# A change to a kernel

A Trainium2 kernel in raw Bass. Each change is traced through the code before it is run; then its result is given, and at the end why.

## The inputs

From the reference program:

~~~python
kernel_name = 'mk_gnn_resnorm_d2_gnn_r32_375d34'
~~~

The reference program's inputs, by name, type and shape:

~~~text
x: float32 [3125, 256]
src: int32 [53125]
dst: int32 [53125]
edge_weight: float32 [53125]
L0_gnn_W_self: float32 [3, 256, 256]
L0_gnn_W_neigh: float32 [3, 256, 256]
L0_gnn_bias: float32 [3, 256]
~~~

## The kernel

This version passes the check below. Parts that the changes do not touch are left out, as marked.

~~~python
from contextlib import ExitStack
import concourse.bass as bass
from concourse import mybir
ALU = mybir.AluOpType
ACT = mybir.ActivationFunctionType
# ... lines 6 to 11 stand in the diff
E = 53125
LAYERS = 3
NP = 125
NT = N // NP
G5 = 5
NG = N // G5
GT = NG // NT
WIN = 128
ROWS = E // NP
KT = D // 128
LO = 2048.0
CHUNKS = (7, 6, 6, 6)
CW = max(CHUNKS)
STARTS = [sum(CHUNKS[:c]) for c in range(len(CHUNKS))]
BANKS = (4, 3, 3, 3, 3, 3, 3, 3)
BANK_STARTS = [sum(BANKS[:u]) for u in range(len(BANKS))]
# ... lines 28 to 36 stand in the diff
EPS = 1e-5
MAGIC = 12582912.0
HI_MAX = 60000.0
SLOTS = 3
def before(v, period, slots):
    if v >= slots:
        return v - slots
    last = (period - 1) - ((period - 1 - v) % slots)
    return last - period
def after(engine, sem, count):
    if isinstance(count, int) and count <= 0:
        return
    engine.wait_ge(sem, count)
# ... lines 50 to 65 left out
def build(nc, x, pairs, dst, heads, ew, w_self, w_neigh, bias, bias_cols, out, feat_t, g_feat, g_matrix):
    with ExitStack() as ctx:
# ... lines 68 to 77 left out
        hot_mem = sb("hot", [128, 4 * NP * CW], F16)
        hot = hot_mem[:, :].rearrange("p (r s n) -> p r s n", r=2, s=2)
# ... lines 80 to 84 left out
        ident = sb("ident", [128, 128], F32)
# ... lines 86 to 89 left out
        rest_t = sb("rest", [128, 2 * D], F32)
        h_sb = sb("h", [NP, 2, D], F32)
        rest = rest_t[0:NP, :].rearrange("p (r f) -> p r f", r=2)
# ... lines 93 to 96 left out
        small = sb("small", [NP, 64], F32)
        general = sb("general", [1, 1], I32)
        ramp = early[:, 0:NP * CW].rearrange("p (v n) -> p v n", n=CW)
        key_src = early[:, NP * CW:NP * CW + NG]
        key_dst = early[:, NP * CW + NG:NP * CW + 2 * NG]
# ... lines 102 to 104 left out
        w1 = late[:, 0:KT * D].rearrange("p (k n) -> p k n", k=KT)
        bias_row = late[0:NP, KT * D:KT * D + D]
        ramp_d = late[:, 768:768 + D]
# ... lines 108 to 123 left out
        x_turned = area(11072, G5, KT * NP, counts_mem_wide[:, :].bitcast(F32))
        rest_all = area(12352, NT, D)
        lo_scale = tmp[:, 18752:18752 + D]
        work = hot_mem[:, :].bitcast(F32)
# ... lines 128 to 136 stand in the diff
        agg = [ps(f"agg{q}", [128, 512]) for q in range(3)]
        own = [ps(f"own{q}", [128, 512]) for q in range(2)]
        turn = [ps(f"turn{q}", [128, 512]) for q in range(2)]
        mix = ps("mix", [128, 512])
        built = [turn[1], mix]
        msg = [own[1], agg[0], own[0], agg[1]]
        rows_in, heads_in = sem("rows_in"), sem("heads_in")
        found_in, win_in, win_w_in = sem("found_in"), sem("win_in"), sem("win_w_in")
        bias_in, bias_row_in, wn_in, ws_in = sem("bias_in"), sem("bias_row_in"), sem("wn_in"), sem("ws_in")
        feat_loaded = [sem(f"feat_loaded{q}") for q in range(G5)]
        x_turned_stored = [sem(f"x_turned_stored{q}") for q in range(G5)]
# ... lines 148 to 152 left out
        dve_step, keys_ok, keys_turned, act_step = sem("dve_step"), sem("keys_ok"), sem("keys_turned"), sem("act_step")
        keys_kept = sem("keys_kept")
        hot_ok, summed, kept = sem("hot_ok"), sem("summed"), sem("kept")
        xt_kept, feat_read = sem("xt_kept"), sem("feat_read")
        msg_ok, hi_ok, rest_ok, lo_ok = sem("msg_ok"), sem("hi_ok"), sem("rest_ok"), sem("lo_ok")
        range_seen = sem("range_seen")
        agg_ok, h_ok = sem("agg_ok"), sem("h_ok")
        h_turned, ht_kept = sem("h_turned"), sem("ht_kept")
        late_ok, edges_ok, edges_turned, factor_ok, scattered, w1_ok = (
            sem("late_ok"), sem("edges_ok"), sem("edges_turned"), sem("factor_ok"), sem("scattered"), sem("w1_ok"))
        xb_ok, var_ok, root_ok, mixed, out_ok = (
            sem("xb_ok"), sem("var_ok"), sem("root_ok"), sem("mixed"), sem("out_ok"))
# ... lines 165 to 167 left out
        var2_ok, root2_ok, res_ok = sem("var2_ok"), sem("root2_ok"), sem("res_ok")
        x_tiles = x.rearrange("(r p b) f -> r p b f", r=G5, p=NP)
        out_tiles = out.rearrange("(r p b) f -> r p b f", r=G5, p=NP)
        self_w = w_self.rearrange("l (k p) n -> l p k n", p=128)
        neigh_w = w_neigh.rearrange("l (k p) n -> l p k n", p=128)
        def wide_slot(q):
            return feat_in[:, q, :] if q < SLOTS else feat_out[:, (2, 0)[q - SLOTS], :]
        def halves(slot):
            return slot[:, 0:KT * NP].rearrange("p (k n) -> p k n", k=KT)
        def out_slot(q):
            return feat_out[:, q, 0:KT * NP].rearrange("p (k n) -> p k n", k=KT)
        per_row = [len([b for b in range(G5) if b % SLOTS == q]) for q in range(SLOTS)]
        def nth(n, j, b):
# ... lines 181 to 219 left out
        def _(sp):
            sp.dma_start(heads_i, heads.rearrange("(a r) -> a r", a=1).broadcast_to([NP, ROWS])
                         ).then_inc(heads_in, 16)
# ... lines 223 to 234 stand in the diff
                        for q in range(G5 if j == 0 else 0):
                            sp.wait_ge(x_turned_stored[q], 16 * G5)
                    elif n % 2 == 0:
                        for q in range(SLOTS):
                            sp.wait_ge(feat_stored[q], 16 * per_row[q] * (G5 * (layer - 1) + j + 1))
                    for b in range(G5):
                        q, slot = b % SLOTS, feat_in[:, b % SLOTS, :]
                        if n % 2 == 0:
                            q, slot = b, wide_slot(b)
                            if j > 0:
                                sp.wait_ge(feat_read, NT * n + G5 * (j - 1) + b + 1)
                            elif b < SLOTS:
                                sp.wait_ge(feat_read, NT * n + before(b, G5, SLOTS) + 1)
                            else:
                                out_q = (2, 0)[b - SLOTS]
                                sp.wait_ge(feat_stored[out_q], 16 * per_row[out_q] * G5 * layer)
                        elif j == 0 and b < SLOTS:
                            sp.wait_ge(feat_read, NT * n - G5 + b + 1)
                        else:
                            sp.wait_ge(feat_read, NT * n + G5 * j + before(b, G5, SLOTS) + 1)
                        sp.dma_start(slot[:, 0:KT * NP], feat_t[layer, G5 * j + b]).then_inc(feat_loaded[q], 16)
                        if n == 5:
                            if j == 0 and b < SLOTS:
                                sp.wait_ge(feat_read, NT * n)
                                sp.wait_ge(feat_stored[b], 16 * per_row[b] * G5 * (LAYERS - 1))
# ... lines 260 to 264 left out
            for layer in range(LAYERS):
                if layer:
                    load_features(layer, 2 * layer)
                    sp.wait_ge(feat_read, 2 * NT * layer)
                    sp.dma_start(ws[:, :, :], self_w[layer]).then_inc(ws_in, 16)
                load_features(layer, 2 * layer + 1)
                if layer + 1 < LAYERS:
                    sp.wait_ge(feat_read if layer else msg_ok, NT * (2 * layer + 1))
                    sp.dma_start(wn[:, :, :], neigh_w[layer + 1]).then_inc(wn_in, 16)
        @block.gpsimd
        def _(pool):
            nc.gpsimd.memset(ident[:, :], 0.0).then_inc(pool_step, 1)
# ... lines 277 to 300 left out
            def see_tile(layer, j, b):
                at = 2 * (NT * layer + G5 * j + b)
                pool.wait_ge(hi_ok, NT * layer + G5 * j + b + 1)
                pool.wait_ge(range_seen, at + 2)
                tile = messages[:, G5 * j + b, 0:D]
                nc.gpsimd.tensor_tensor(square[:, :], tile, tile, ALU.mult).then_inc(range_seen, 1)
                pool.wait_ge(range_seen, at + 3)
                nc.gpsimd.tensor_tensor(squares[:, :], squares[:, :], square[:, :], ALU.add).then_inc(range_seen, 1)
# ... lines 309 to 313 left out
            nc.gpsimd.memset(lo_scale, LO).then_inc(pool_step, 1)
            pool.wait_ge(pool_step, 2)
            def low(j):
                for b in range(G5):
                    pool.wait_ge(rest_ok, G5 * j + b + 1)
                    nc.gpsimd.tensor_tensor(messages[:, G5 * j + b, D:2 * D], rest_all[:, G5 * j + b, :], lo_scale,
                                            ALU.mult).then_inc(lo_ok, 1)
            rows(pool, low)
            see_range(0)
            pool.wait_ge(hot_ok, NC_ROW * G5)
# ... lines 324 to 327 left out
            pool.dma_start(bias_row, bias[LAYERS - 1:LAYERS, :].broadcast_to([NP, D])).then_inc(bias_row_in, 16)
            see_range(1)
            pool.wait_ge(bias_row_in, 16)
            def store_out(j, b):
                j, b = (j - 1, b + G5) if b < 0 else (j, b)
                pool.wait_ge(res_ok, G5 * j + b + 1)
                pool.dma_start(out_tiles[j, :, b, :], res_sb[:, b % 2, :]).then_inc(out_stored[b % 2], 16)
            def add_bias(j):
                for b in range(G5):
                    q = b % SLOTS
# ... lines 338 to 347 stand in the diff
            nc.gpsimd.memset(square[:, :], 0.0).then_inc(special_done, 1)
            def general_path():
                nc.gpsimd.iota(g_ramp, pattern=[[1, N]], base=0, channel_multiplier=0,
# ... lines 351 to 377 left out
        def _(pe):
            pe.wait_ge(constants, 3)
            pe.wait_ge(wn_in, 16)
            def first_messages(j):
                def message(j, b):
                    j, b = (j - 1, b + G5) if b < 0 else (j, b)
                    pe.wait_ge(xt_kept, G5 * j + b + 1)
                    after(pe, rest_ok, G5 * j + before(b, G5, 4) + 1)
                    for k in range(KT):
                        ins = nc.tensor.matmul(msg[b % 4][0:NP, 0:D], halves(x_turned[:, b, :])[:, k, :],
                                               wn[:, k, :], start=(k == 0), stop=(k == KT - 1))
                    ins.then_inc(msg_ok, 1)
                for b in range(G5):
                    pe.wait_ge(feat_loaded[b], 16 * loaded(0, j, b))
                    after(pe, xt_kept, G5 * j + before(b, G5, 2) + 1)
                    for k in range(KT):
                        ins = nc.tensor.transpose(turn[b % 2][:, k * NP:(k + 1) * NP],
                                                  wide_slot(b)[0:NP, k * 128:(k + 1) * 128],
                                                  ident[0:NP, 0:NP])
                    ins.then_inc(feat_read, 1)
# ... lines 398 to 406 left out
            pe.wait_ge(xt_kept, NT)
            for bank, keys in ((own, vc), (turn, vd)):
                for t in range(5):
                    to = bank[t // 4][:, WIN * (t % 4):WIN * (t % 4) + NP]
                    ins = nc.tensor.transpose(to, keys[:, t, :], ident[0:NP, 0:NP])
            ins.then_inc(keys_turned, 1)
            pe.wait_ge(keys_kept, 4)
            def count(j, b, g):
                k = max(k for k in range(NB_TILE) if BANK_STARTS[k] <= g)
                u, at = b * NB_TILE + k, (g - BANK_STARTS[k]) * NP
                if g in STARTS:
                    pe.wait_ge(hot_ok, NC_ROW * j + b * len(CHUNKS) + STARTS.index(g) + 1)
# ... lines 419 to 423 left out
                ins = nc.tensor.matmul(built[u % 2][0:NP, at:at + NP], one[0], one[1],
                                       start=True, stop=True)
                if at == (BANKS[k] - 1) * NP:
                    ins.then_inc(summed, 1)
            for b in range(G5):
                for g in range(GT):
                    count(0, b, g)
            def turn_h(layer, j, b):
                t = NT * layer + G5 * j + b
                pe.wait_ge(h_ok, t + 1)
                after(pe, ht_kept, t)
                for k in range(KT):
                    ins = nc.tensor.transpose(turn[0][:, k * NP:(k + 1) * NP],
                                              h_sb[:, b % G5 % 2, k * 128:(k + 1) * 128], ident[0:NP, 0:NP])
                ins.then_inc(h_turned, 1)
            def aggregate(layer):
                n = 2 * layer + 1
                def mix_h(j, b):
                    t = G5 * j + b
                    pe.wait_ge(ht_kept, 2 * NT + t + 1)
                    after(pe, out_ok, t)
                    for k in range(KT):
                        ins = nc.tensor.matmul(mix[0:NP, 0:D], ut_sb[:, b % G5 % 2, k, :], w1[:, k, :],
                                               start=(k == 0), stop=(k == KT - 1))
                    ins.then_inc(mixed, 1)
                def turn_edges():
                    pe.wait_ge(edges_ok, 1)
                    for q, window in enumerate((win_w, win_s, win_j)):
                        ins = nc.tensor.transpose(turn[1][:, q * GW:(q + 1) * GW], window[0:GW, :],
                                                  ident[0:GW, 0:GW])
# ... lines 454 to 462 stand in the diff
                        tile = NT * layer + G5 * j + b
                        lagged = not (isinstance(j, int) and j == 0 and b == 0)
                        read, base = (own_read, 0) if layer == 2 else (h_ok, NT * layer)
                        after(pe, read, base + G5 * j + before(b, G5, 3) + 1)
                        if build:
                            pe.wait_ge(kept, NB_ROW * (j + 1))
                        g = 0
                        for q in range(NT):
                            if not lagged and q in (0, 4):
                                pe.wait_ge(lo_ok, NT * (layer + 1) - (3 if q == 0 else 0))
                            ins = nc.tensor.matmul(agg[b % 3][0:NP, :], counts[:, G5 * q + b, bass.ds(j * NP, NP)],
                                                   messages[:, q, :], start=(q == 0), stop=(q == NT - 1))
                            if q == NT - 1:
                                ins.then_inc(agg_ok, 1)
                            if q == 6:
                                pe.wait_ge(feat_loaded[b % SLOTS], 16 * loaded(n, j, b))
                                after(pe, read, base + G5 * j + before(b, G5, 2) + 1)
                                for k in range(KT):
# ... lines 481 to 497 stand in the diff
                if layer == 0:
                    row(0, build=True)
                    with pe.Fori(1, G5 - 1) as j:
                        row(j, build=True)
                    pe.wait_ge(kept, NB_ROW * G5)
                    row(G5 - 1)
                elif layer == 1:
                    row(0)
                    with pe.Fori(1, 3) as j:
                        row(j)
                    row(3, edges=True, scattering=True)
                    row(4, scattering=True)
# ... lines 510 to 515 stand in the diff
                    turn_h(2, G5, -1)
                    mix_h(G5, -1)
            def messages_of(layer):
                n = 2 * layer
                pe.wait_ge(wn_in, 16 * (layer + 1))
                def row(j):
                    first = isinstance(j, int) and j == 0
                    for b in range(G5):
                        if first and b == 0:
                            pe.wait_ge(h_ok, NT * layer - 1)
                        if first and b == 2:
                            turn_h(layer - 1, G5, -1)
                        pe.wait_ge(feat_loaded[b], 16 * loaded(n, j, b))
                        after(pe, rest_ok, NT * layer + G5 * j + before(b, G5, 4) + 1)
                        for k in range(KT):
                            ins = nc.tensor.matmul(msg[b % 4][0:NP, 0:D], halves(wide_slot(b))[:, k, :],
                                                   wn[:, k, :], start=(k == 0), stop=(k == KT - 1))
                        ins.then_inc(feat_read, 1)
                rows(pe, row)
            aggregate(0)
# ... lines 536 to 542 stand in the diff
                with pe.Fori(0, ROWS) as r:
                    pe.wait_ge(g_key_ok, r + 1)
                    nc.tensor.transpose(turn[0][0:NP, 0:NP], g_keys, ident[0:NP, 0:NP]).then_inc(g_keys_t, 1)
                pe.wait_ge(g_in, 32)
                banks = agg + own + turn + [mix]
                for layer in range(LAYERS):
                    with pe.Fori(0, ROWS) as r:
# ... lines 550 to 557 left out
                    with pe.Fori(0, NT) as t:
                        at = t + (NT * layer + 1)
                        pe.wait_ge(g_tile_in, at * 32)
                        pe.wait_ge(g_mean_ok, at)
                        for q, side in enumerate((g_h, g_mean)):
                            for k in range(KT):
                                ins = nc.tensor.transpose(agg[0][:, (2 * q + k) * NP:(2 * q + k + 1) * NP],
                                                          side[:, k * 128:(k + 1) * 128], ident[0:NP, 0:NP])
                        ins.then_inc(g_turned, 1)
                        pe.wait_ge(g_kept, at if layer < 2 else t * 2 + (2 * NT + 1))
                        for q in range(4):
                            ins = nc.tensor.matmul(own[0][0:NP, 0:D], g_t[:, q, :], (ws, wn)[q // 2][:, q % 2, :],
                                                   start=(q == 0), stop=(q == 3))
                        ins.then_inc(g_prod, 1)
                        if layer == 2:
                            pe.wait_ge(g_unit, t + 1)
                            for k in range(KT):
                                ins = nc.tensor.transpose(agg[0][:, k * NP:(k + 1) * NP],
                                                          g_mean[:, k * 128:(k + 1) * 128], ident[0:NP, 0:NP])
                            ins.then_inc(g_turned, 1)
                            pe.wait_ge(g_kept, t * 2 + (2 * NT + 2))
                            for k in range(KT):
                                ins = nc.tensor.matmul(own[1][0:NP, 0:D], g_t[:, k, :], w1[:, k, :],
                                                       start=(k == 0), stop=(k == 1))
                            ins.then_inc(g_prod, 1)
            if_general(pe, general_path)
        @block.scalar
        def _(act):
            act.dma_start(rows_a, dst[0:E].rearrange("(p n) -> p n", n=ROWS)).then_inc(rows_in, 16)
            act.dma_start(rows_b, dst[1:E + 1].rearrange("(p n) -> p n", n=ROWS)).then_inc(rows_in, 16)
            def hi_of(layer, j, b):
                nc.scalar.activation(messages[:, G5 * j + b, 0:D], msg[b % 4][0:NP, 0:D], ACT.Copy).then_inc(hi_ok, 1)
            def first_row(j):
# ... lines 591 to 594 left out
                for b in range(G5):
                    tile = G5 * j + b
                    act.wait_ge(feat_read, tile + 1)
                    after(act, x_turned_stored[b], 16 * j)
                    after(act, msg_ok, tile - G5 + 1)
                    nc.scalar.activation(x_turned[:, b, :], turn[b % 2][:, 0:KT * NP],
# ... lines 601 to 608 stand in the diff
                first_row(j)
            hi(G5, -1)
            act.wait_ge(keys_turned, 1)
            for bank, keys in ((own, key_src), (turn, key_dst)):
                nc.scalar.activation(keys[:, 0:4 * NP].rearrange("p (t g) -> p t g", t=4),
                                     bank[0][:, :].rearrange("p (t g) -> p t g", g=WIN)[:, :, 0:NP],
                                     ACT.Copy).then_inc(keys_kept, 1)
                nc.scalar.activation(keys[:, 4 * NP:NG], bank[1][:, 0:NP], ACT.Copy).then_inc(keys_kept, 1)
# ... lines 617 to 619 left out
            for b in range(G5):
                act.wait_ge(x_turned_stored[b], 16 * G5)
            def keep_counts(j, b, units):
                for u in units:
                    m = BANKS[u]
                    act.wait_ge(summed, NB_ROW * j + b * NB_TILE + u + 1)
                    nc.scalar.activation(counts[:, :, bass.ds(j * NP + b * GT + BANK_STARTS[u], m)],
                                         built[u % 2][0:NP, 0:m * NP].rearrange(
                                             "p (m k) -> p k m", m=m), ACT.Copy).then_inc(kept, 1)
            for b in range(G5):
                keep_counts(0, b, range(NB_TILE))
            def keep_h(layer, j, b):
                j, b = (j - 1, b + G5) if b < 0 else (j, b)
                q, t = b % SLOTS, NT * layer + G5 * j + b
                act.wait_ge(h_turned, t + 1)
                after(act, feat_stored[q], 16 * (nth(layer, j, b) - 1))
                for k in range(KT):
                    ins = nc.scalar.activation(out_slot(q)[:, k, :], turn[0][:, k * NP:(k + 1) * NP], ACT.Relu,
                                               bias=bias_t[:, layer, k:k + 1])
                ins.then_inc(ht_kept, 1)
                act.wait_ge(ht_kept, t + 1)
# ... lines 641 to 655 left out
            def keep_hi(layer):
                act.wait_ge(agg_ok, NT * layer)
                act.wait_ge(range_seen, 2 * NT * layer + 2)
                def row(j):
                    for b in range(G5):
                        act.wait_ge(feat_read, 2 * NT * layer + G5 * j + b + 1)
# ... lines 662 to 666 left out
            def keep_row(j):
                for b in range(G5):
                    if not (isinstance(j, int) and j == 0 and b == 0):
                        keep_h(1, j, b - 1)
            keep_row(0)
            with act.Fori(1, 3) as j:
                keep_row(j)
            act.wait_ge(edges_turned, 1)
            nc.scalar.activation(turned, turn[1][:, 0:3 * GW].rearrange("p (q g) -> p q g", q=3),
# ... lines 676 to 705 stand in the diff
                act.wait_ge(g_zeroed, 1)
                for half in range(2):
                    act.dma_start(g_matrix.rearrange("(p n) a -> p (n a)", n=1024)[:, half * 512:half * 512 + 512],
                                  g_zero[0:64, :]).then_inc(g_cleared, 16)
                act.wait_ge(g_cleared, 32)
                with act.Fori(0, ROWS) as r:
                    act.dma_start(g_pair, pairs[bass.ds(r * NP, NP), :]).then_inc(g_pair_in, 16)
                    act.dma_start(g_w, ew[bass.ds(r * NP, NP)].rearrange("(p a) -> p a", a=1)).then_inc(g_w_in, 16)
                    act.wait_ge(g_scat, r * 16 + 16)
                act.dma_start(w1, g_matrix.rearrange("(k p n) a -> p k (n a)", k=KT, p=128)).then_inc(g_in, 16)
                for layer in range(LAYERS):
                    with act.Fori(0, ROWS) as r:
                        act.dma_start(g_pair, pairs[bass.ds(r * NP, NP), :]).then_inc(g_pair_in, 16)
# ... lines 719 to 722 left out
                    to = out if layer == LAYERS - 1 else g_feat[layer]
                    with act.Fori(0, NT) as t:
                        act.dma_start(g_h, feat[bass.ds(t * NP, NP), :]).then_inc(g_tile_in, 16)
                        act.dma_start(g_x, x[bass.ds(t * NP, NP), :]).then_inc(g_tile_in, 16)
                        for q in range(2 if layer == 2 else 1):
                            act.wait_ge(g_turned, t + (NT * layer + 1) if layer < 2 else t * 2 + (2 * NT + 1 + q))
                            n = 4 if q == 0 else 2
                            nc.scalar.activation(g_t[:, 0:n, :],
                                                 agg[0][:, 0:n * NP].rearrange("p (q n) -> p q n", q=n),
                                                 ACT.Copy).then_inc(g_kept, 1)
# ... lines 733 to 737 left out
                        act.dma_start(to[bass.ds(t * NP, NP), :], g_st).then_inc(g_stored, 16)
# ... lines 739 to 742 left out
        def _(dve):
# ... lines 744 to 775 left out
            def split(layer, tile, b):
                dve.wait_ge(hi_ok, NT * layer + tile + 1)
                after(dve, lo_ok, NT * layer + tile - b + before(b, G5, 2) + 1)
                v.tensor_tensor(rest[:, b % 2, :], msg[b % 4][0:NP, 0:D], messages[:, tile, 0:D],
                                ALU.subtract).then_inc(rest_ok, 1)
                dve.wait_ge(rest_ok, NT * layer + tile + 1)
                v.tensor_scalar(messages[:, tile, D:2 * D], rest[:, b % 2, :], LO, None, ALU.mult).then_inc(lo_ok, 1)
# ... lines 783 to 810 left out
            step(v.scalar_tensor_tensor(out=vd, in0=vd, scalar=5.0, in1=jd, op0=ALU.mult, op1=ALU.add))
            step(v.scalar_tensor_tensor(out=vd, in0=vb, scalar=25.0, in1=vd, op0=ALU.mult, op1=ALU.add))
            step(v.scalar_tensor_tensor(out=vd, in0=vd, scalar=1.0, in1=va, op0=ALU.add, op1=ALU.mult))
            v.tensor_scalar(vd, vd, 1.0, None, ALU.subtract).then_inc(keys_ok, 1)
            step(v.scalar_tensor_tensor(out=slot_j, in0=jd, scalar=1.0, in1=va, op0=ALU.add, op1=ALU.mult))
            step(v.tensor_copy(win_s[:, :], f_src[:, 0, :]))
            step(v.tensor_scalar(win_j[:, :], slot_j[:, 0, :], 1.0, None, ALU.subtract))
            dve.wait_ge(keys_kept, 4)
# ... lines 819 to 839 stand in the diff
                                        op0=ALU.is_gt, op1=ALU.mult))
            step.done()
            def make_h(layer, j, b):
                t = NT * layer + G5 * j + b
                dve.wait_ge(agg_ok, t + 1)
                step(v.tensor_scalar(agg_sb[:, b % 2, :], agg[b % 3][0:NP, D:2 * D], 1.0 / LO, None, ALU.mult))
                step(v.tensor_tensor(agg_sb[:, b % 2, :], agg_sb[:, b % 2, :], agg[b % 3][0:NP, 0:D], ALU.add))
                after(dve, h_turned, NT * layer + G5 * j + before(b, G5, 2) + 1)
# ... lines 848 to 861 stand in the diff
            step.end_rows(2 * G5)
            dve.wait_ge(summed, NB_ROW * G5)
            dve.wait_ge(late_ok, 2)
            step(v.memset(win_k, 0.0))
            step(v.tensor_scalar(win_v, win_j[0:GW, :], 0.0, None, ALU.is_ge))
            step(v.scalar_tensor_tensor(out=win_v, in0=win_s[0:GW, :], scalar=float(D), in1=win_v,
                                        op0=ALU.is_lt, op1=ALU.mult))
            step(v.scalar_tensor_tensor(out=win_q, in0=win_s[0:GW, :], scalar=5.0, in1=win_j[0:GW, :],
# ... lines 870 to 874 left out
            def last_use(i):
                mine = win_k[:, bass.ds(i, NL)].unsqueeze(2).broadcast_to([GW, NL, WIN])
                theirs = win_k[:, 0:WIN].unsqueeze(1).broadcast_to([GW, NL, WIN])
                step(v.tensor_tensor(same, mine, theirs, ALU.is_equal))
                step(v.tensor_tensor(same, same, slot_no.unsqueeze(1).broadcast_to([GW, NL, WIN]), ALU.mult))
# ... lines 880 to 887 stand in the diff
                    last_use((G5 * j + b) * NL)
                    make_h(1, j, b).then_inc(h_ok, 1)
            row1(0)
            with dve.Fori(1, 3) as j:
                row1(j)
            step.base += 3 * 5 * G5
            step.start, step.k = step.base, 0
            step(v.tensor_tensor(last[:, 0:WIN], last[:, 0:WIN], slot_no, ALU.is_equal))
            step(v.scalar_tensor_tensor(out=last[:, 0:WIN], in0=win_k[:, 0:WIN], scalar=0.5, in1=last[:, 0:WIN],
# ... lines 897 to 913 stand in the diff
                step(v.bn_stats(small[:, at:at + 6], value))
                v.memset(small[:, 60:61], 0.0)
                v.bn_aggr(small[:, at + 6:at + 8], small[:, at:at + 6]).then_inc(var, 1)
                dve.wait_ge(root, t + 1)
                step(v.reciprocal(small[:, at + 9:at + 10], small[:, at + 8:at + 9]))
            def nth2(j, b):
                return (3, 2)[b % 2] * j + b // 2 + 1
            def finish(j, b):
                j, b = (j - 1, b + G5) if b < 0 else (j, b)
                t = G5 * j + b
                r = res_sb[:, b % 2, :]
                dve.wait_ge(mixed, t + 1)
                after(dve, out_stored[b % 2], 16 * (nth2(j, b) - 1))
                v.tensor_tensor(r, h_sb[:, b % 2, :], mix[0:NP, 0:D], ALU.add).then_inc(out_ok, 1)
                dve.wait_ge(out_ok, t + 1)
                norm(r, 12, t, var2_ok, root2_ok)
                v.tensor_scalar(r, r, small[:, 18:19], small[:, 21:22], ALU.subtract, ALU.mult).then_inc(res_ok, 1)
            def row2(j):
                step.row(j, 7 * G5)
# ... lines 933 to 940 stand in the diff
                    z = h_sb[:, b % 2, :]
                    dve.wait_ge(xb_ok, t + 1)
# ... lines 943 to 948 stand in the diff
            step.base, step.k = step.base + 5 * 7 * G5 - 2, 0
            step.start = step.base
            dve.wait_ge(range_seen, 2 * NT * LAYERS + 2)
            step(v.tensor_reduce(small[:, 42:43], squares[:, :], AX.X, ALU.add))
            step(v.tensor_scalar(small[:, 42:43], small[:, 42:43], HI_MAX * HI_MAX, None, ALU.is_lt))
            step(v.scalar_tensor_tensor(out=small[:, 43:44], in0=small[:, 41:42], scalar=1.0,
                                        in1=small[:, 42:43], op0=ALU.add, op1=ALU.subtract))
            step(v.tensor_reduce(small[:, 44:45], degree[:, :], AX.X, ALU.add))
            v.memset(small[:, 45:46], 1.0).then_inc(checks_ok, 1)
            dve.wait_ge(checked, 1)
            step(v.tensor_scalar(small[0:1, 46:47], turn[1][0:1, 1:2], float(E), None, ALU.not_equal))
            step(v.tensor_scalar(small[0:1, 47:48], turn[1][0:1, 0:1], 0.0, None, ALU.is_gt))
            step(v.tensor_tensor(small[0:1, 46:47], small[0:1, 46:47], small[0:1, 47:48], ALU.max))
            v.tensor_copy(general[0:1, 0:1], small[0:1, 46:47]).then_inc(general_ok, 1)
            finish(G5, -1)
            def general_path():
                dve.wait_ge(g_const, 3)
                one = Steps(dve, g_step)
                one(v.tensor_copy(g_c[:, 0:1], g_part))
                one(v.tensor_scalar(g_later, g_ramp[:, 0:NP], g_c[:, 0:1], None, ALU.is_gt))
                one.done()
                per = 7
                with dve.Fori(0, ROWS) as r:
# ... lines 972 to 980 left out
                    v.tensor_scalar(g_keys, g_zero[:, 0:NP], g_c[:, 5:6], None, ALU.add).then_inc(g_key_ok, 1)
# ... lines 982 to 985 left out
                    v.scalar_tensor_tensor(out=g_c[:, 10:11], in0=g_c[:, 6:7], scalar=float(D * D), in1=g_c[:, 5:6],
                                           op0=ALU.mult, op1=ALU.add).then_inc(g_step2, 1)
                    dve.wait_ge(g_step2, r + 1)
                    v.tensor_scalar(g_idx, g_c[:, 10:11], float(D * D), None, ALU.add).then_inc(g_idx_ok, 1)
# ... lines 990 to 999 left out
                for layer in range(LAYERS):
                    one(v.memset(g_sum, 0.0))
                    one.done()
                    with dve.Fori(0, ROWS) as r:
# ... lines 1004 to 1007 left out
                        v.tensor_scalar(g_hot, g_ramp, g_c[:, 1:2], None, ALU.is_equal).then_inc(g_hot_ok, 1)
# ... lines 1009 to 1017 left out
                    with dve.Fori(0, NT) as t:
                        one.row(t, per)
                        at = t + (NT * layer + 1)
                        degrees = g_sum[:, t, D:D + 1]
# ... lines 1022 to 1044 left out
def kernel(x, src, dst, edge_weight, L0_gnn_W_self, L0_gnn_W_neigh, L0_gnn_bias):
# ... lines 1046 to 1066 left out
    feat_t = nc.dram_tensor("feat_t", (LAYERS, NT, 128, KT * NP), F32, kind="Internal").ap()
    g_feat = [nc.dram_tensor(f"g_feat{q}", (N, D), F32, kind="Internal").ap() for q in range(LAYERS - 1)]
    g_matrix = nc.dram_tensor("g_matrix", (D * D, 1), F32, kind="Internal").ap()
    build(nc, *args, out, feat_t, g_feat, g_matrix)
    return run(nc, [arrays], core_ids=[0]).results[0]["out"]
~~~

## The check

Each version is built for the chip and then run in the instruction-level simulator with its race detector on. The run must end, and the outputs must be finite and agree with the reference within bounds. A version can fail by a data race, a semaphore race, a deadlock, NaN or inf, wrong values, a read of memory that it has not written, or a refusal by the build. The simulator fills memory that was never written with NaN and refuses most reads of bytes that still belong to an earlier tile.

## Change 1, to the kernel above

~~~diff
--- before.py
+++ after.py
@@ -6,6 +6,7 @@
 AX = mybir.AxisListType
 F32 = mybir.dt.float32
 F16 = mybir.dt.float16
+BF16 = mybir.dt.bfloat16
 I32 = mybir.dt.int32
 N = 3125
 D = 256
@@ -28,9 +29,10 @@
 NB_TILE = len(BANKS)
 NB_ROW = G5 * NB_TILE
 NC_ROW = G5 * len(CHUNKS)
-HEAD = 8
-EARLY_BANKS = 2
+BUILD_SUMS = 22
+EARLY_BANKS = 4
 GW = 56
+GH = GW // 2
 GS = 7
 NL = 9
 LW = 15 * NL
@@ -128,9 +130,11 @@
         same = hot_mem[0:GW, 0:NL * WIN].rearrange("p (i n) -> p i n", n=WIN)
         win_k, last = hot_mem[0:GW, 1152:1152 + LW], hot_mem[0:GW, 1288:1288 + LW]
         win_v, win_q = work[0:GW, 712:712 + WIN], work[0:GW, 840:840 + WIN]
-        factor = work[:, 712:712 + 2 * D].rearrange("p (q f) -> p q f", q=2)
-        turned = work[:, 1224:1224 + 3 * GW].rearrange("p (q g) -> p q g", q=3)
-        hot_j = work[:, 1392:1392 + 5 * GW].rearrange("p (g j) -> p g j", j=5)
+        factor = work[:, 712:712 + D].bitcast(BF16).rearrange("p (q f) -> p q f", q=2)
+        turned = work[:, 968:968 + 3 * GW].rearrange("p (q g) -> p q g", q=3)
+        hot_j = work[:, 1136:1136 + 5 * GW // 2].bitcast(BF16).rearrange("p (g j) -> p g j", j=5)
+        parts = hot_mem[:, 2552:2552 + 15 * GW].bitcast(BF16).rearrange("p (q g j) -> p q g j", q=3, j=5)
+        part = work[:, 1696:1696 + GW // 2].bitcast(BF16)
         ut_sb = work[:, 0:2 * D].rearrange("p (q k n) -> p q k n", q=2, k=KT)[:, :, :, 0:NP]
         res_sb = work[0:NP, 512:512 + 2 * D].rearrange("p (q f) -> p q f", q=2)
         agg_sb = rest
@@ -223,12 +227,19 @@
             sp.dma_start(bias_t[:, :, :], bias_cols).then_inc(bias_in, 16)
             sp.dma_start(wn[:, :, :], neigh_w[0]).then_inc(wn_in, 16)
             sp.dma_start(ws[:, :, :], self_w[0]).then_inc(ws_in, 16)
-            def load_x(j):
+            def load_x(j, b):
+                after(sp, feat_read, G5 * j + b - G5 + 1)
+                sp.dma_start(wide_slot(b)[0:NP, :], x_tiles[j, :, b, :]).then_inc(feat_loaded[b], 16)
+            def store_x(j):
                 for b in range(G5):
-                    after(sp, feat_read, G5 * j + b - G5 + 1)
-                    sp.dma_start(wide_slot(b)[0:NP, :], x_tiles[j, :, b, :]).then_inc(feat_loaded[b], 16)
+                    sp.wait_ge(xt_kept, G5 * j + b + 1)
+                    sp.dma_start(feat_t[0, G5 * j + b], x_turned[:, b, :]).then_inc(x_turned_stored[b], 16)
+                    if j + 1 < G5:
+                        load_x(j + 1, b)
+            for b in range(G5):
+                load_x(0, b)
             for j in range(G5):
-                load_x(j)
+                store_x(j)
             def load_features(layer, n):
                 def load(j):
                     if n == 1:
@@ -338,10 +349,11 @@
                     pool.wait_ge(x_loaded[q], 16 * nth(0, j, b))
                     nc.gpsimd.tensor_tensor(feat_out[0:NP, q, :], feat_out[0:NP, q, :], bias_row,
                                             ALU.add).then_inc(xb_ok, 1)
-                    if not (isinstance(j, int) and b == 0):
-                        store_out(j, b - 1)
+                    if not (isinstance(j, int) and b < 2):
+                        store_out(j, b - 2)
                     see_tile(2, j, b)
             rows(pool, add_bias)
+            store_out(G5, -2)
             store_out(G5, -1)
             pool.wait_ge(out_stored[0], 16 * 15)
             pool.wait_ge(out_stored[1], 16 * 10)
@@ -454,9 +466,12 @@
                     ins.then_inc(edges_turned, 1)
                 def scatter(g):
                     pe.wait_ge(factor_ok, g + 1)
+                    if g == GH:
+                        pe.wait_ge(w1_ok, 2)
                     for k, bank in enumerate((mix, turn[1])):
-                        ins = nc.tensor.matmul(bank[:, 5 * g:5 * g + 5], factor[:, g % 2, k * 128:(k + 1) * 128],
-                                               hot_j[:, g, :], start=True, stop=True)
+                        to = bank[:, 0:3 * 5 * GH].rearrange("p (q c) -> p q c", q=3)[:, :, 5 * (g % GH):5 * (g % GH) + 5]
+                        ins = nc.tensor.matmul(to, factor[:, g % 2, k * 128:(k + 1) * 128],
+                                               parts[:, :, g, :], start=True, stop=True)
                     ins.then_inc(scattered, 1)
                 def row(j, build=False, edges=False, scattering=False):
                     for b in range(G5):
@@ -481,17 +496,17 @@
                                     ins = nc.tensor.matmul(own[b % 2][0:NP, 0:D], halves(feat_in[:, b % SLOTS, :])[:, k, :],
                                                            ws[:, k, :], start=(k == 0), stop=(k == KT - 1))
                                 ins.then_inc(feat_read, 1)
-                            if q == 12 and lagged:
+                            if q == (18 if layer == 2 else 12) and lagged:
                                 turn_h(layer, j, b - 1)
-                            if q == 20 and layer == 2 and lagged:
-                                mix_h(j, b - 1)
+                            if q == 10 and layer == 2 and not (isinstance(j, int) and j == 0 and b < 2):
+                                mix_h(j, b - 2)
                             if q == 16 and edges and b == 0:
                                 turn_edges()
                             if scattering and q >= 10 and q % 2 == 0 and (q - 10) // 2 < GS and not (j == 3 and b == 0):
                                 first = (G5 * (j - 3) + b - 1) * GS
                                 if first < GW:
                                     scatter(first + (q - 10) // 2)
-                            while build and q >= HEAD and g * (NT - HEAD) < (q - HEAD + 1) * GT:
+                            while build and g < GT and g * BUILD_SUMS < (q + 1) * GT:
                                 count(j + 1, b, g)
                                 g += 1
                 pe.wait_ge(ws_in, 16 * (layer + 1))
@@ -510,6 +525,7 @@
                 else:
                     rows(pe, row)
                 if layer == 2:
+                    mix_h(G5, -2)
                     pe.wait_ge(checks_ok, 1)
                     nc.tensor.matmul(turn[1][0:1, 0:2], small[:, 45:46], small[:, 43:45], start=True, stop=True
                                      ).then_inc(checked, 1)
@@ -536,7 +552,7 @@
             messages_of(1)
             aggregate(1)
             messages_of(2)
-            pe.wait_ge(w1_ok, 2)
+            pe.wait_ge(w1_ok, 4)
             aggregate(2)
             def general_path():
                 pe.wait_ge(g_const, 3)
@@ -601,8 +617,6 @@
                                          ACT.Copy).then_inc(xt_kept, 1)
                     if not (isinstance(j, int) and b == 0):
                         hi(j, b - 1)
-                    act.wait_ge(xt_kept, tile + 1)
-                    act.dma_start(feat_t[0, tile], x_turned[:, b, :]).then_inc(x_turned_stored[b], 16)
                 return hi
             hi = first_row(0)
             with act.Fori(1, G5) as j:
@@ -676,30 +690,24 @@
                                  ACT.Copy).then_inc(act_step, 1)
             keep_row(3)
             keep_row(4)
-            act.wait_ge(scattered, GW)
-            for k, bank in enumerate((mix, turn[1])):
-                nc.scalar.activation(w1[:, k, :], bank[:, 0:D], ACT.Copy).then_inc(w1_ok, 1)
             keep_hi(2)
-            def finish_ut(j, b):
-                j, b = (j - 1, b + G5) if b < 0 else (j, b)
-                t = G5 * j + b
-                act.wait_ge(h_turned, 2 * NT + t + 1)
-                after(act, mixed, G5 * j + before(b, G5, 2) + 1)
-                nc.scalar.activation(ut_sb[:, b % 2, :, :],
-                                     turn[0][:, 0:KT * NP].rearrange("p (k n) -> p k n", k=KT),
-                                     ACT.Copy).then_inc(ht_kept, 1)
-                act.wait_ge(var2_ok, t + 1)
-                nc.scalar.activation(small[:, 20:21], small[:, 19:20], ACT.Sqrt, bias=small[:, 40:41]
-                                     ).then_inc(root2_ok, 1)
+            def root(to, at, ok, count):
+                act.wait_ge(ok, count)
+                nc.scalar.activation(small[:, at + 1:at + 2], small[:, at:at + 1], ACT.Sqrt, bias=small[:, 40:41]
+                                     ).then_inc(to, 1)
             def row(j):
                 for b in range(G5):
+                    t = G5 * j + b
+                    root(root_ok, 7, var_ok, t + 1)
+                    act.wait_ge(h_turned, 2 * NT + t + 1)
+                    after(act, mixed, G5 * j + before(b, G5, 2) + 1)
+                    nc.scalar.activation(ut_sb[:, b % 2, :, :],
+                                         turn[0][:, 0:KT * NP].rearrange("p (k n) -> p k n", k=KT),
+                                         ACT.Copy).then_inc(ht_kept, 1)
                     if not (isinstance(j, int) and b == 0):
-                        finish_ut(j, b - 1)
-                    act.wait_ge(var_ok, G5 * j + b + 1)
-                    nc.scalar.activation(small[:, 8:9], small[:, 7:8], ACT.Sqrt, bias=small[:, 40:41]
-                                         ).then_inc(root_ok, 1)
+                        root(root2_ok, 19, var2_ok, t)
             rows(act, row)
-            finish_ut(G5, -1)
+            root(root2_ok, 19, var2_ok, NT)
             def general_path():
                 act.dma_start(g_bias, bias.rearrange("(a l) d -> a (l d)", a=1).broadcast_to([NP, LAYERS * D])
                               ).then_inc(g_in, 16)
@@ -819,21 +827,21 @@
             def degree_of(t, j):
                 step(v.tensor_scalar(no_use, slot_j[:, t, :], float(j + 1), 0.0, ALU.is_equal, ALU.add,
                                      accum_out=degree[:, G5 * t + j:G5 * t + j + 1]))
-            def make_hot(j, b, degrees=False):
-                for c, n in enumerate(CHUNKS):
-                    w = b * len(CHUNKS) + c
-                    after(dve, summed, NB_ROW * j + 2 * (w - 2) + 2)
-                    for q, keys in enumerate((key_src, key_dst)):
-                        ins = v.tensor_tensor(
-                            hot[:, w % 2, q, 0:NP * n].rearrange("p (v n) -> p v n", n=n), ramp[:, :, 0:n],
-                            keys[:, bass.ds(j * NP + b * GT + STARTS[c], n)].unsqueeze(1).broadcast_to([128, NP, n]),
-                            ALU.is_equal)
-                    ins.then_inc(hot_ok, 1)
-                    if degrees:
-                        for i in range(c, G5, len(CHUNKS)):
-                            degree_of(b, i)
-            for b in range(G5):
-                make_hot(0, b, degrees=True)
+            def make_hot(j, w, degrees=False):
+                b, c = divmod(w, len(CHUNKS))
+                n = CHUNKS[c]
+                after(dve, summed, NB_ROW * j + 2 * (w - 2) + 2)
+                for q, keys in enumerate((key_src, key_dst)):
+                    ins = v.tensor_tensor(
+                        hot[:, w % 2, q, 0:NP * n].rearrange("p (v n) -> p v n", n=n), ramp[:, :, 0:n],
+                        keys[:, bass.ds(j * NP + b * GT + STARTS[c], n)].unsqueeze(1).broadcast_to([128, NP, n]),
+                        ALU.is_equal)
+                ins.then_inc(hot_ok, 1)
+                if degrees:
+                    for i in range(c, G5, len(CHUNKS)):
+                        degree_of(b, i)
+            for w in range(NC_ROW):
+                make_hot(0, w, degrees=True)
             step(v.tensor_scalar(inv_deg[:, :], degree[:, :], 1.0, None, ALU.max))
             step(v.reciprocal(inv_deg[:, :], inv_deg[:, :]))
             step(v.scalar_tensor_tensor(out=inv_deg[:, :], in0=degree[:, :], scalar=0.0, in1=inv_deg[:, :],
@@ -848,14 +856,21 @@
                 return v.scalar_tensor_tensor(out=h_sb[:, b % 2, :], in0=agg_sb[:, b % 2, :],
                                               scalar=inv_deg[:, bass.ds(G5 * j + b, 1)], in1=own[b % 2][0:NP, 0:D],
                                               op0=ALU.mult, op1=ALU.add)
-            def row0(j):
+            def row0(j, last=False):
                 step.row(j, 2 * G5)
                 for b in range(G5):
-                    make_hot(j + 1, b)
+                    for w in range(4 * b + 2, 4 * b + 6):
+                        if w < NC_ROW:
+                            make_hot(j + 1, w)
+                        elif not last:
+                            make_hot(j + 2, w - NC_ROW)
                     make_h(0, j, b).then_inc(h_ok, 1)
+            for w in range(2):
+                make_hot(1, w)
             row0(0)
-            with dve.Fori(1, G5 - 1) as j:
+            with dve.Fori(1, G5 - 2) as j:
                 row0(j)
+            row0(G5 - 2, last=True)
             step.row(G5 - 1, 2 * G5)
             for b in range(G5):
                 make_h(0, G5 - 1, b).then_inc(h_ok, 1)
@@ -880,8 +895,8 @@
                 step(v.tensor_reduce(last[:, bass.ds(i, NL)], same, AX.X, ALU.max))
             def make_factor(g):
                 after(dve, scattered, g - 1)
-                v.tensor_scalar(factor[:, g % 2, :], ramp_d, turned[:, 1, g:g + 1], turned[:, 0, g:g + 1],
-                                ALU.is_equal, ALU.mult).then_inc(factor_ok, 1)
+                v.tensor_scalar(factor[:, g % 2, :], ramp_d, turned[:, 1, g:g + 1], None,
+                                ALU.is_equal).then_inc(factor_ok, 1)
             def row1(j):
                 step.row(j, 5 * G5)
                 for b in range(G5):
@@ -897,17 +912,33 @@
                                         op0=ALU.is_gt, op1=ALU.mult))
             dve.wait_ge(win_w_in, 16)
             v.tensor_tensor(win_w[0:GW, :], win_w[0:GW, :], last[:, 0:WIN], ALU.mult).then_inc(edges_ok, 1)
+            def join_parts(half):
+                dve.wait_ge(scattered, GH * (half + 1))
+                n = min(5 * GH, D - half * 5 * GH)
+                for k, bank in enumerate((mix, turn[1])):
+                    v.tensor_reduce(w1[:, k, bass.ds(half * 5 * GH, n)],
+                                    bank[:, 0:3 * 5 * GH].rearrange("p (q c) -> p c q", q=3)[:, 0:n, :],
+                                    AX.X, ALU.add).then_inc(w1_ok, 1)
             for t in range(3 * G5, NT):
                 if t == 3 * G5 + 1:
                     dve.wait_ge(act_step, 1)
                     for j in range(5):
                         ins = v.tensor_scalar(hot_j[:, :, j], turned[:, 2, :], float(j), None, ALU.is_equal)
                     step(ins)
+                    for q in range(3):
+                        step(v.tensor_copy(part, turned[:, 0, :]))
+                        step(v.tensor_tensor(parts[:, q], hot_j,
+                                             part.unsqueeze(2).broadcast_to([128, GW, 5]), ALU.mult))
+                        if q < 2:
+                            step(v.tensor_tensor(turned[:, 0, :], turned[:, 0, :], part, ALU.subtract))
                 first = (t - 3 * G5 - 1) * GS
+                if first == GH:
+                    join_parts(0)
                 if 0 <= first < GW:
                     for g in range(first, first + GS):
                         make_factor(g)
                 make_h(1, t // G5, t % G5).then_inc(h_ok, 1)
+            join_parts(1)
             step.done()
             split_rows(2)
             def norm(value, at, t, var, root):
@@ -933,8 +964,6 @@
                 if not isinstance(j, int):
                     step.start = step.start - 2
                 for b in range(G5):
-                    if not (isinstance(j, int) and b == 0):
-                        finish(j, b - 1)
                     t = G5 * j + b
                     make_h(2, j, b).then_inc(own_read, 1)
                     dve.wait_ge(own_read, t + 1)
@@ -943,6 +972,8 @@
                     step(v.tensor_tensor(z, z, feat_out[0:NP, b % SLOTS, :], ALU.add))
                     norm(z, 0, t, var_ok, root_ok)
                     v.tensor_scalar(z, z, small[:, 6:7], small[:, 9:10], ALU.subtract, ALU.mult).then_inc(h_ok, 1)
+                    if not (isinstance(j, int) and b == 0):
+                        finish(j, b - 1)
             row2(0)
             with dve.Fori(1, G5) as j:
                 row2(j)
~~~

### Trace

1. Hunks in order.
 - BF16, BUILD_SUMS=22, EARLY_BANKS=4 and GH=28 are added; HEAD goes.
 - `factor`, `turned`, `hot_j`, `parts` and `part` are laid out anew inside `hot_mem`.
 - SP now stores `x_turned` and interleaves the loads (`xt_kept`, `x_turned_stored`, `feat_loaded`).
 - Pool stores out tile b-2 in place of b-1.
 - PE scatters three bf16 parts into `mix` and `turn[1]`. In layer 2 `turn_h` moves to q=18 and `mix_h` to q=10 with lag 2. Counts are spread over all q, and `w1_ok` goes to 4.
 - ACT loses the `w1` copies and `finish_ut`. Its row becomes root, `ut_sb`, root2 of the previous tile.
 - DVE runs `make_hot` two chunks ahead, writes `w1` through `join_parts`, and calls `finish` after h of the next tile.

2. Does the new layout fit? `hot_mem` holds 4*125*7 = 3500 F16, which is 1750 fp32 words. `factor` takes 712..968, `turned` 968..1136, `hot_j` 1136..1276, `parts` 1276..1696 and `part` 1696..1724. They are disjoint and inside 1750. Some window names are defined in lines left out, so their columns cannot be compared.

3. x stores. SP waits `xt_kept` 5j+b+1 before reading `x_turned[:, b]`. ACT waits `x_turned_stored[b]` 16*j before it rewrites the slot. `load_x(j+1, b)` waits `feat_read` 5j+b+1, which PE gives after transposing tile (j,b). The removed ACT self-wait served only the DMA that moved, and its replacement is SP's own wait.

4. `make_hot` ahead. Before `make_h(0,j,b)` DVE builds chunks of row j+1 up to w=4b+5. That one waits `summed` for 40(j+1)+8b+8, the counts PE performs within tile b. PE needs `hot_ok` only up to chunk 4b+3 there. Chunks 20 and 21 become chunks 0 and 1 of row j+2, and the slots continue because 20 is even. By q=11, g reaches 13, so four banks (ends 4, 7, 10, 13) are complete before `turn_h` at q=12, which suits EARLY_BANKS=4. ACT's use of that constant is left out.

5. Scatter. The output is 3x5 columns with step 140, at most 420 fp32 in a 512-word bank. The moving operand is 3x5 bf16 against a bf16 stationary operand. DVE `join_parts(0)` at t=20 waits `scattered` 28. PE issued g=21..27 in tile 19, whose factors precede `make_h` of 19. PE `scatter(28)` waits `w1_ok` 2, which `join_parts(0)` gives before `make_factor(28)`. The second half has n = min(140, 116) = 116. Four increments match `pe.wait_ge(w1_ok, 4)`. The three bf16 parts of the weight keep about 24 bits.

6. Layer 2, ordinary tile, as a question: can PE, ACT and DVE block each other at t=7? DVE `finish(6)` needs `mixed` 7, given by PE in tile 8 at q=10, which needs `ht_kept` of 6 and `out_ok` 6. DVE then needs `root2_ok` 7. ACT gives it after `ut_sb` of 7, which needs `h_turned` of 7 from PE tile 8 at q=18. PE reaches q=18 without any DVE step beyond `make_h` of 7 and h of 7. No cycle forms here. Pool adds bias for a tile before storing tile t-2, so `xb_ok` does not lag either.

7. Which `h_sb` slot does the moved `finish` read? The slot is `b % 2` with b restarting each row. At j=1, b=0, DVE runs `make_h(2, 1, 0)`, which writes `h_sb[:, 0]`. Then `v.tensor_scalar(z, z, ...).then_inc(h_ok, 1)` writes slot 0 again. Then `finish(1, -1)` becomes (0, 4) and reads `h_sb[:, 4 % 2]`, slot 0 also. Before the change `finish` ran ahead of `make_h`, so slot 0 still held tile 4. Now it holds tile 5, and out tile 4 would be computed from tile 5's features. The same holds for j=2, 3, 4.

8. Is that read ordered after the z write at least? The waits in `finish` are `mixed` 5 and `out_stored[0]` for an older store. `mixed` 5 comes from `mix_h` of tile 4 in PE tile 6 at q=10. PE waits `h_ok` of tile 5 only in `turn_h` at q=18, which is later. `own_read` 6 precedes the z write. In `row2` and `finish` DVE itself never waits `h_ok`. So the z write and the `tensor_tensor` read of slot 0 have no semaphore between them. The Trainium skill's VectorE page says the DRAIN does not make a same-engine read after write safe. The kernel acts on that elsewhere with `dve.wait_ge(own_read, t + 1)` and `dve.wait_ge(out_ok, t + 1)`. Previously `mixed` of the tile read implied `h_ok` of that same tile. This is an unordered write and read of the same bytes, met at tile 5.

9. The end of layer 2. PE runs `mix_h(G5, -2)`, then `pe.wait_ge(checks_ok, 1)`, and only then `turn_h(2, G5, -1)`. DVE increments `checks_ok` after `row2` has ended. The last `row2` trip contains `finish(4, 3)`, t=23, whose `norm` waits `root2_ok` 24. ACT gives the 24th in its tile 24, after `act.wait_ge(h_turned, 2 * NT + 25)`. That count comes from `turn_h(2, G5, -1)`. The cycle is PE on `checks_ok`, DVE on `root2_ok`, ACT on `h_turned`. It closes on every schedule, but only at tile 24.

10. Other layer 2 buffers. `ut_sb` slot 0 for tile 5j waits `mixed` 5j, issued at q=10 before `turn_h` of 5j at q=18. `res_sb` waits `out_stored`. The root columns 7/8 and 19/20 are separate. These stay ordered.

11. Ranking. Three faults stand: the unordered `h_sb` slot 0 read at tile 5, the stale-tile arithmetic of the same read, and the certain hang at tile 24. The value fault cannot be compared if the run hangs. The race comes about nineteen tiles before the hang, so a detector that reports at the access should stop there. If it does not count same-engine pairs, the hang is what shows. The forecast is a data race on `h_sb`, with deadlock the close second.

Verdict before the run: it fails with a data race (chance of passing: 2 in 100).

### Result

The version failed with a data race.

~~~text
RaceCondition: Single-core race (core 0)
READ(h) without proper synchronization with prior op WRITE(h) which is DVE instruction #751, but this READ is only synchronized with DVE instructions through #750.
Prior Instruction I-10238 : DVE TensorScalarPtr wait:S[dve_step]>=R[DVE_tmp_10235] out=[dt.float32@h_set:[[512, 125], [1, 256]]] in=[dt.float32@h_set:[[512, 125], [1, 256]], dt.float32@small_set+6:[[64, 125], [1, 1]], dt.float32@small_set+9:[[64, 125], [1, 1]]] op0=AluOpType.subtract reverse0=False op1=AluOpType.mult reverse1=False apply_transpose=False is_tensor_scalar_addr=False is_scalar_tensor_tensor=False is_tensor_tensor_scan=False negate_second_output=False  update:S[h_ok]++1
Current Instruction I-10253 : DVE TensorTensor wait:S[out_stored0]>=R[DVE_tmp_10250] out=[dt.float32@hot_set+512:[[1750, 125], [1, 256]]] in=[dt.float32@h_set:[[512, 125], [1, 256]], dt.float32@mix_set:[[512, 125], [1, 256]]] op=AluOpType.add  update:S[out_ok]++1
~~~

## Trying a fix

Steps 7 and 8 found it: write #751 (I-10238) is the `z` normalization, and I-10253, covered only through #750, is the add in `finish(1, -1)`. Layer 2 needs a separate home for `b == 4`. Step 9's hang on `checks_ok` is mended too.

~~~diff
--- before.py
+++ after.py
@@ -139,4 +139,7 @@
         res_sb = work[0:NP, 512:512 + 2 * D].rearrange("p (q f) -> p q f", q=2)
         agg_sb = rest
+        h_last = work[0:NP, 1024:1024 + D]
+        def h_slot(layer, b):
+            return h_last if layer == 2 and b % G5 == G5 - 1 else h_sb[:, b % G5 % 2, :]
         agg = [ps(f"agg{q}", [128, 512]) for q in range(3)]
         own = [ps(f"own{q}", [128, 512]) for q in range(2)]
@@ -447,5 +450,5 @@
                 for k in range(KT):
                     ins = nc.tensor.transpose(turn[0][:, k * NP:(k + 1) * NP],
-                                              h_sb[:, b % G5 % 2, k * 128:(k + 1) * 128], ident[0:NP, 0:NP])
+                                              h_slot(layer, b)[:, k * 128:(k + 1) * 128], ident[0:NP, 0:NP])
                 ins.then_inc(h_turned, 1)
             def aggregate(layer):
@@ -527,8 +530,8 @@
                 if layer == 2:
                     mix_h(G5, -2)
+                    turn_h(2, G5, -1)
                     pe.wait_ge(checks_ok, 1)
                     nc.tensor.matmul(turn[1][0:1, 0:2], small[:, 45:46], small[:, 43:45], start=True, stop=True
                                      ).then_inc(checked, 1)
-                    turn_h(2, G5, -1)
                     mix_h(G5, -1)
             def messages_of(layer):
@@ -854,5 +857,5 @@
                 step(v.tensor_tensor(agg_sb[:, b % 2, :], agg_sb[:, b % 2, :], agg[b % 3][0:NP, 0:D], ALU.add))
                 after(dve, h_turned, NT * layer + G5 * j + before(b, G5, 2) + 1)
-                return v.scalar_tensor_tensor(out=h_sb[:, b % 2, :], in0=agg_sb[:, b % 2, :],
+                return v.scalar_tensor_tensor(out=h_slot(layer, b), in0=agg_sb[:, b % 2, :],
                                               scalar=inv_deg[:, bass.ds(G5 * j + b, 1)], in1=own[b % 2][0:NP, 0:D],
                                               op0=ALU.mult, op1=ALU.add)
@@ -956,5 +959,5 @@
                 dve.wait_ge(mixed, t + 1)
                 after(dve, out_stored[b % 2], 16 * (nth2(j, b) - 1))
-                v.tensor_tensor(r, h_sb[:, b % 2, :], mix[0:NP, 0:D], ALU.add).then_inc(out_ok, 1)
+                v.tensor_tensor(r, h_slot(2, b), mix[0:NP, 0:D], ALU.add).then_inc(out_ok, 1)
                 dve.wait_ge(out_ok, t + 1)
                 norm(r, 12, t, var2_ok, root2_ok)
@@ -968,5 +971,5 @@
                     make_h(2, j, b).then_inc(own_read, 1)
                     dve.wait_ge(own_read, t + 1)
-                    z = h_sb[:, b % 2, :]
+                    z = h_slot(2, b)
                     dve.wait_ge(xb_ok, t + 1)
                     step(v.tensor_tensor(z, z, feat_out[0:NP, b % SLOTS, :], ALU.add))
~~~

Tiles 4 and 5 no longer share bytes, and `mixed` 5 still orders tile 4's write before its late read. Words 1024..1280 of `work` follow `res_sb` and stay below 1750; `join_parts(1)` has waited for every scatter that read them. Turning tile 24 before `checks_ok` frees `root2_ok` 24. The remaining risk is a left-out user of those words or a fault in the tail that the race hid. Chance of passing: 82 in 100.

The patched version passed the check.

The pass confirms that no race and no hang remains on the simulated schedule; the patched version was not run on a chip. It cures the fault by giving the late reader its own bytes, adds no wait, and keeps the later `finish`. It gives up 256 idle words of `work` in layer 2. No run tested the move of `turn_h(2, G5, -1)` alone. Layers 0 and 1 have no `finish`, so they need no mending.

## Why change 1 failed

A tile that is read after the next tile has been written needs storage that the next tile does not use. `b % 2` gives that inside a row, but not across the boundary of a row of five. The Trainium skill's VectorE page adds that the DRAIN does not make a same-engine read after write safe when no semaphore stands between two consecutive instructions. Before the change, `finish` ran ahead of `make_h`, and `mixed` implied that tile's `h_ok`.

A second rule covers the tail: work that another engine needs before it can give a semaphore must precede the wait for that semaphore.

A chip would be harmed: even with perfect ordering, tile 4's output would use tile 5's data (not run).

The trace in hindsight. The forecast was right. Steps 7 and 8 decided it.

No run of the failing version reached the hang of step 9, whose cycle recounts: `root2_ok` 24 needs `h_turned` 75, which PE gave only after `checks_ok`. The patched version has both mends and passed, so the hang was not shown alone. In its tail `turn_h(2, G5, -1)` precedes the wait, while `mix_h(G5, -1)` stays behind it, which is safe because only the final `finish(G5, -1)` needs `mixed` 25.

Step 1 lists EARLY_BANKS=4 as added, though the diff raises it from 2. It also says that the counts are spread over all q, but with BUILD_SUMS=22 the last one, g=24, is issued at q=21, and q=22 to 24 have none. Steps 2 and 4 left unseen window names and ACT's use of EARLY_BANKS open.

To carry over. When a consumer is moved behind the next tile's producer on the same engine, run the slot index across the row boundary: with an odd row length and `b % 2`, the last tile and the next row's first share a slot. Also recheck each tail wait for work that the added lag now leaves behind it.
